# A change to a kernel

A Trainium2 kernel in raw Bass for eight cores. Each change is traced through the code before it is run; then its result is given, and at the end why.

## The inputs

From the reference program:

~~~python
kernel_name = 'mk_flamingo_gated_d1_seqx_r8_f29c62'
~~~

The reference program's inputs, by name, type and shape, before any split over the cores:

~~~text
x: float32 [16, 128, 128]
ctx_1024: float32 [16, 77, 128]
g_xattn: float32 [1]
g_ffn: float32 [1]
L0_xattn_Wq: float32 [128, 128]
L0_xattn_Wkv: float32 [128, 256]
L0_xattn_Wproj: float32 [128, 128]
L0_xattn_q_gamma: float32 [8]
L0_xattn_k_gamma: float32 [8]
L0_ffn_Wg: float32 [128, 8]
L0_ffn_bg: float32 [8]
L0_ffn_W1: float32 [8, 128, 512]
L0_ffn_b1: float32 [8, 512]
L0_ffn_W3: float32 [8, 128, 512]
L0_ffn_b3: float32 [8, 512]
L0_ffn_W2: float32 [8, 512, 128]
L0_ffn_b2: float32 [8, 128]
~~~

## The kernel

This version passes the check below. Parts that the changes do not touch are left out, as marked.

~~~python
import numpy as np
import concourse.bass as bass
from concourse import mybir
from concourse.alu_op_type import AluOpType as ALU
from contextlib import ExitStack
CORES = 8
BATCHES = 16
NB = BATCHES // CORES
P = 128
D = 128
T = NB * P
HEADS = 16
HD = D // HEADS
KEYS = 77
KP = KEYS + 1
FF = 512
EXPERTS = 8
FB = FF // P
UNITS = EXPERTS * FB
EW = 3 * FF
SLOT = 32
ROWG = P // SLOT
BLK = HEADS // ROWG
VPITCH = SLOT + HD
NK = NB * KEYS
LN_EPS, RMS_EPS, TOP_EPS = 1e-5, 1e-6, 1e-6
PAIRS = UNITS // 2
EP = FB // 2
LAG = 3
FFB = 4
NCH = 3
A_COLS = dict(wkv=2 * D, ctxT=NB * KP, wq=D, xT=T)
B_COLS = dict(gq=HD, gk=HD, bg=EXPERTS, iota=EXPERTS, wg=EXPERTS, b1=UNITS, b3=UNITS, b2=D,
              wp=D)
def places(cols):
    at, start = {}, 0
    for name, width in cols.items():
        at[name] = slice(start, start + width)
        start += width
    return at, start
A_AT, A_W = places(A_COLS)
B_AT, B_W = places(B_COLS)
XT_AT, WP_AT = A_AT["xT"].start, B_AT["wp"].start
PLAIN = (0, EXPERTS - 1)
SPLIT = EXPERTS - len(PLAIN)
POOL_FIRST = [(2, 1), (2, 2), (3, 0), (3, 1)]
POOL_LO = {2: [(4, 0)], 3: [(4, 1), (3, 2)], 4: [(5, 0)], 5: [(5, 1)], 6: [(6, 0)], 7: [(6, 1), (4, 2)], 8: [(5, 2)], 9: [(6, 2)]}
HB, LEAD = 4, 2
WARM = dict(on=5, sq=5, xn=4)
HOLD = dict(start=(2 * P,) * 3, norm=(4 * P, 4 * P, 2 * P))
FIRST_STEPS, STEPS = 6, 3
LOADS = [(1, 0), (1, 1), (0, 0), (0, 1), (0, 2), (1, 2)] + [(e, k) for e in range(2, EXPERTS) for k in range(NCH)]
AHEAD = 3
HELD = 6
ADDED = (6, 7, 9, 11, 13, 15)
def piece(k):
    return slice(k * FF, (k + 1) * FF)
def build(nc, in_a, in_b, in_g, in_w, c_rows, out):
    f32, f32r, u32 = mybir.dt.float32, mybir.dt.float32r, mybir.dt.uint32
    ACT, AX = mybir.ActivationFunctionType, mybir.AxisListType
    with ExitStack() as stack:
        def sb(name, shape, dt=f32):
            return stack.enter_context(nc.sbuf_tensor(name, shape, dt))
        def sem(name):
            return stack.enter_context(nc.semaphore(name))
# ... lines 66 to 69 left out
        bg, wg = (b_sb[:, B_AT[n]] for n in ("bg", "wg"))
# ... lines 71 to 75 left out
        w_raw = sb("w_raw", [P, EXPERTS, EW])
        w_hi, w_lo = sb("w_hi", [P, SPLIT, EW], f32r), sb("w_lo", [P, SPLIT, EW], f32r)
# ... lines 78 to 82 left out
        of_head, of_row, of_dim = sb("of_head", [P, HEADS]), sb("of_row", [P, BLK]), sb("of_dim", [P, HD])
# ... lines 84 to 87 left out
        ksq, kln, ky, kt, kg, kn = (sb(n, [P, NK]) for n in ("ksq", "kln", "ky", "kt", "kg", "kn"))
        early = sb("early", [P, 3, NB, P])
        xsq, qsq, qln = (early[:, i, :, :] for i in range(3))
        qy, qt, qg, qS = (sb(n, [P, NB, P]) for n in ("qy", "qt", "qg", "qS"))
        kbd = sb("kbd", [P, NB, BLK, KEYS])
        m_t, mS = sb("m_t", [P, NB, P]), sb("mS", [P, NB, P], f32r)
        va, ones = sb("va", [KEYS, NB, ROWG, BLK * VPITCH]), sb("ones", [KEYS, BLK * VPITCH])
        wide = sb("wide", [P, NB * ROWG, BLK * P])
        probs = wide[0:KEYS, :, :].rearrange("p (b r) t -> p b r t", b=NB)
        rden, oT = sb("rden", [P, NB, P]), sb("oT", [P, NB, P])
        wpg, wpc, wsum, wmean = sb("wpg", [P, D]), sb("wpc", [P, D]), sb("wsum", [P, 1]), sb("wmean", [P, 1])
        csq, xn = sb("csq", [P, NB, D + 1]), sb("xn", [P, NB, D])
        eps_root, neg_half = sb("eps_root", [P, 1]), sb("neg_half", [P, 1])
        csum, rx = sb("csum", [P, NB]), sb("rx", [P, NB])
        x2 = sb("x2", [P, NB, P])
        x2h, x2l = sb("x2h", [P, T], f32r), sb("x2l", [P, T], f32r)
        lg, ex, pr = (sb(n, [P, NB, EXPERTS]) for n in ("lg", "ex", "pr"))
        r4, s4 = sb("r4", [P, NB]), sb("s4", [P, NB])
        top, topi, topf = sb("top", [P, NB, 8]), sb("topi", [P, NB, 8], u32), sb("topf", [P, NB, 2])
        e12, cw = sb("e12", [P, NB, 2, EXPERTS]), sb("cw", [P, NB, EXPERTS])
        cT = sb("cT", [EXPERTS, T])
        cbc, hf = wide[:, 0:EXPERTS // 2, :].rearrange("p g (k t) -> p (g k) t", k=2), wide[:, EXPERTS // 2:EXPERTS // 2 + FFB, :]
        hh, hl = sb("hh", [P, HB, 2 * T], f32r), sb("hl", [P, HB, 2 * T], f32r)
        yt, acc = early[:, 0:2, :, :].rearrange("p e b t -> p e (b t)"), early[:, 2, :, :].rearrange("p b t -> p (b t)")
        bank = [stack.enter_context(nc.psum_tensor(f"bank{i}", [P, 512], f32)) for i in range(8)]
        cm_ps, xc_ps, q_ps, k_ps = bank[0][:, 0:D], bank[7][:, 0:T], [bank[1][:, 0:P], bank[2][:, 0:P]], bank[3][:, 0:NK]
        msq_ps, msk_ps, v_ps = [bank[4][:, 0:P], bank[5][:, 0:P]], bank[6][:, 0:NK], bank[0][0:KEYS, 0:T]
        max_ps = [[bank[3], bank[6], bank[4], bank[7]], [bank[5], bank[3], bank[6], bank[5]]]
        mT_ps = [bank[0][:, 0:P], bank[2][:, 0:P]]
        score = [[bank[1], bank[2], bank[4], bank[7]], [bank[5], bank[3], bank[6], bank[0]]]
        o_ps = [bank[1][:, 0:P], bank[4][:, 0:P]]
        den_ps = [bank[1][:, P:2 * P], bank[5][:, 0:P]]
        c_eps, c_ps = [bank[7][:, 0:D + 1], bank[2][:, 0:D + 1]], [bank[7][:, 0:D], bank[2][:, 0:D]]
        x2T_ps = [bank[6][:, 0:P], bank[7][:, 0:P]]
        lg_ps = bank[2][:, 0:NB * EXPERTS]
        cT_ps, acc_ps = bank[6][0:EXPERTS, T:2 * T], bank[3][:, 0:T]
# ... lines 124 to 126 left out
        y_ps = [bank[6 + e % 2][:, 0:T] for e in range(EXPERTS)]
        a_in, xT_in, b_in, wp_in, g_in, out_done = (
            sem(n) for n in ("a_in", "xT_in", "b_in", "wp_in", "g_in", "out_done"))
        w_in = [[sem(f"w_in{e}_{k}") for k in range(NCH)] for e in range(EXPERTS)]
        hi_done = [sem(f"hi_done{e}") for e in range(EXPERTS)]
        lo_done = [sem(f"lo_done{e}") for e in range(EXPERTS)]
        low_done = sem("low_done")
        init, one_done, id_done, half_done, mt_init, pool_init, center_done, head_done, row_done, pick_done, tanh_done = (
            sem(n) for n in ("init", "one_done", "id_done", "half_done", "mt_init", "pool_init", "center_done", "head_done", "row_done", "pick_done",
                             "tanh_done"))
        dve_step = sem("dve_step")
        cm_full, wc_done, k_full, xc_full, q_full, v_full = (
            sem(n) for n in ("cm_full", "wc_done", "k_full", "xc_full", "q_full", "v_full"))
        ksq_done, xsq_done, qsq_done, v_done = (sem(n) for n in ("ksq_done", "xsq_done", "qsq_done", "v_done"))
        msk_full, msq_full = sem("msk_full"), sem("msq_full")
        kln_done, ky_done, kt_done, kg_done, ku_done, kn_done, kbd_done = (
            sem(n) for n in ("kln_done", "ky_done", "kt_done", "kg_done", "ku_done", "kn_done", "kbd_done"))
        kbd1_done = sem("kbd1_done")
        qln_done, qy_done, qt_done, qg_done, qu_done, qS_done = (
            sem(n) for n in ("qln_done", "qy_done", "qt_done", "qg_done", "qu_done", "qS_done"))
        max_full, max_done = [sem(f"max_full{b}") for b in range(NB)], [sem(f"max_done{b}") for b in range(NB)]
        mT_full = sem("mT_full")
        mS_done, mS1_done = sem("mS_done"), sem("mS1_done")
        score_full, probs_done = sem("score_full"), sem("probs_done")
        den_full, o_full, rden_done, oT_done = (sem(n) for n in ("den_full", "o_full", "rden_done", "oT_done"))
        wpg_done, wpc_done = sem("wpg_done"), sem("wpc_done")
        c_full, csum_done, rx_done, xn_done, x2T_full, x2_done = (
            sem(n) for n in ("c_full", "csum_done", "rx_done", "xn_done", "x2T_full", "x2_done"))
        x2h_done, x2l_done, lg_full, lg_done, ex_done, route_step = (
            sem(n) for n in ("x2h_done", "x2l_done", "lg_full", "lg_done", "ex_done", "route_step"))
# ... lines 157 to 162 left out
        ROUTED = 12
        block = stack.enter_context(nc.Block())
        def nth(b, j):
            return b * ROWG + j
        def rows(r):
            return slice(SLOT * r, SLOT * (r + 1))
        def half(h):
            return slice(2 * SLOT * h, 2 * SLOT * (h + 1))
        def cols(i):
            return slice(P * i, P * (i + 1))
        def on_vector(t):
            return EP <= t < PAIRS - EP and t % 2 == 1
        def by_unit(t):
            return t < EP + LEAD
        def before(t):
            return t - 3 if t in (3, 4) else t - 2
        @block.sync
        def _(sp):
            sp.dma_start(a_sb[:, 0:XT_AT], in_a[:, 0:XT_AT]).then_inc(a_in, 16)
            sp.dma_start(a_sb[:, XT_AT:A_W], in_a[:, XT_AT:A_W]).then_inc(xT_in, 16)
            sp.dma_start(b_sb[:, :], in_b[:, 0:WP_AT]).then_inc(b_in, 16)
            for i in range(BLK):
                sp.dma_start(wp_sb[rows(i), :], in_b[:, WP_AT:B_W].rearrange("(r i d) c -> i r d c", r=ROWG, i=BLK)[i]
                             ).then_inc(wp_in, 16)
            for n, (e, k) in enumerate(LOADS):
                if n == HELD:
                    sp.wait_ge(probs_done, 1)
                if n >= AHEAD:
                    ahead_e, ahead_k = LOADS[n - AHEAD]
                    sp.wait_ge(w_in[ahead_e][ahead_k], 16)
                sp.dma_start(w_raw[:, e, piece(k)], in_w[e, :, piece(k)]).then_inc(w_in[e][k], 16)
            sp.wait_ge(cT_done, 1)
            sp.dma_start(c_rows, cT[:, :]).then_inc(rows_out, 16)
            sp.wait_ge(rows_out, 16)
            for e in range(EXPERTS):
                if e:
                    sp.wait_ge(c_in[e - 1], 16)
                sp.dma_start(cbc[:, e, :], c_rows[e:e + 1, :].to_broadcast([P, T])).then_inc(c_in[e], 16)
            sp.wait_ge(out_ready, NB)
            sp.dma_start(out, acc[:, :]).then_inc(out_done, 16)
            sp.wait_ge(out_done, 16)
        @block.gpsimd
        def _(pool):
            def split_lo(e, k):
                pool.wait_ge(hi_done[e], k + 1)
                s = piece(k)
                nc.gpsimd.tensor_tensor(w_lo[:, e - 1, s], w_raw[:, e, s], w_hi[:, e - 1, s].bitcast(f32),
                                        ALU.subtract).then_inc(lo_done[e], 1)
            nc.gpsimd.memset(ident, 1.0).then_inc(one_done, 1)
            pool.wait_ge(one_done, 1)
            nc.gpsimd.affine_select(ident, ident, [[-1, P]], ALU.is_equal, 0.0, base=0, channel_multiplier=1).then_inc(id_done, 1)
            nc.gpsimd.memset(neg_half[:, :], -0.5).then_inc(half_done, 1)
            nc.gpsimd.memset(m_t[:, :, :], 0.0).then_inc(mt_init, 1)
            nc.gpsimd.memset(va[:, :, :, :], 0.0).then_inc(pool_init, 1)
            nc.gpsimd.memset(ones[:, :], 0.0).then_inc(pool_init, 1)
            pool.wait_ge(pool_init, 2)
            nc.gpsimd.memset(ones[:, :].rearrange("p (i s) -> p i s", i=BLK)[:, :, 0:HD], 1.0).then_inc(pool_init, 1)
            pool.wait_ge(ky_done, 1)
            nc.gpsimd.tensor_tensor(kt[:, :], ky[:, :], ky[:, :], ALU.mult).then_inc(kt_done, 1)
            for b in range(NB):
                pool.wait_ge(qy_done, b + 1)
                nc.gpsimd.tensor_tensor(qt[:, b, :], qy[:, b, :], qy[:, b, :], ALU.mult).then_inc(qt_done, 1)
            pool.wait_ge(kbd_done, 1)
            nc.gpsimd.tensor_tensor(kbd[:, 1, :, :], kn[:, KEYS:NK].unsqueeze(1).to_broadcast([P, BLK, KEYS]),
                                    of_row[:, :].unsqueeze(2).to_broadcast([P, BLK, KEYS]), ALU.mult).then_inc(kbd1_done, 1)
            split_lo(2, 0)
            pool.wait_ge(half_done, 1)
            for b in range(NB):
                pool.wait_ge(csum_done, b + 1)
                nc.gpsimd.tensor_tensor(rx[:, b:b + 1], csum[:, b:b + 1], neg_half[:, :], ALU.pow).then_inc(rx_done, 1)
            pool.wait_ge(x2l_done, NB)
            for e, k in POOL_FIRST:
                split_lo(e, k)
            for t in range(EP, PAIRS - EP):
                if not on_vector(t):
                    if t >= HB + EP:
                        pool.wait_ge(down_done, t - HB + 1)
                    units = 1 if by_unit(t) else 2
                    for k in range(0, 2, units):
                        pool.wait_ge(hh_done, 2 * (t - EP) + k + units)
                        s = slice(k * T, (k + units) * T)
                        nc.gpsimd.tensor_tensor(hl[:, t % HB, s], hf[:, t % FFB, s], hh[:, t % HB, s].bitcast(f32),
                                                ALU.subtract).then_inc(hl_done, units)
                for e, k in POOL_LO.get(t, []):
                    split_lo(e, k)
        @block.scalar
        def _(act):
            act.dma_start(gates[:, :], in_g).then_inc(g_in, 16)
            nc.scalar.preload_act_table_set("exp_and_others")
            act.wait_ge(g_in, 16)
            nc.scalar.activation(gates[:, :], gates[:, :], ACT.Tanh).then_inc(tanh_done, 1)
            nc.scalar.preload_act_table_set("natural_log_exp_and_others")
            def split_hi(e, k):
                act.wait_ge(w_in[e][k], 16)
                s = piece(k)
                nc.scalar.copy(w_hi[:, e - 1, s], w_raw[:, e, s]).then_inc(hi_done[e], 1)
# ... lines 259 to 262 left out
            for b in range(NB):
                act.wait_ge(q_full, b + 1)
                nc.scalar.activation(qsq[:, b, :], q_ps[b], ACT.Square).then_inc(qsq_done, 1)
            act.wait_ge(init, 3)
            act.wait_ge(msk_full, 1)
            nc.scalar.activation(kln[:, :], msk_ps, ACT.Ln, bias=bias_k[:, 0:1]).then_inc(kln_done, 1)
            act.wait_ge(msq_full, 1)
            nc.scalar.activation(qln[:, 0, :], msq_ps[0], ACT.Ln, bias=bias_q[:, 0:1]).then_inc(qln_done, 1)
            act.wait_ge(kln_done, 1)
            nc.scalar.activation(ky[:, :], kln[:, :], ACT.Exp, scale=-0.5).then_inc(ky_done, 1)
            act.wait_ge(qln_done, 1)
            nc.scalar.activation(qy[:, 0, :], qln[:, 0, :], ACT.Exp, scale=-0.5).then_inc(qy_done, 1)
            act.wait_ge(msq_full, 2)
            nc.scalar.activation(qln[:, 1, :], msq_ps[1], ACT.Ln, bias=bias_q[:, 0:1]).then_inc(qln_done, 1)
            act.wait_ge(qln_done, 2)
            nc.scalar.activation(qy[:, 1, :], qln[:, 1, :], ACT.Exp, scale=-0.5).then_inc(qy_done, 1)
            act.wait_ge(pool_init, 1)
            act.wait_ge(v_full, 1)
            for b in range(NB):
                nc.scalar.copy(va[:, b, :, :].rearrange("p i (r s) -> p r i s", r=ROWG)[:, :, :, 0:HD],
                               v_ps[:, cols(b)].rearrange("p (r i d) -> p r i d", r=ROWG, i=BLK)).then_inc(v_done, 1)
            act.wait_ge(b_in, 16)
            def prob(b, r):
                act.wait_ge(score_full, nth(b, r) + 1)
                nc.scalar.activation(probs[:, b, r, :], score[b][r][0:KEYS, :], ACT.Exp).then_inc(probs_done, 1)
            def max_rows(h):
                act.wait_ge(mT_full, h + 1)
                nc.scalar.copy(mS[half(h), 0, :], mT_ps[0][half(h), :]).then_inc(mS_done, 1)
            max_rows(0)
            prob(0, 0)
            max_rows(1)
            for r in range(1, ROWG):
                prob(0, r)
            for r in range(ROWG):
                prob(1, r)
            def square(b):
                act.wait_ge(c_full, b + 1)
                nc.scalar.activation(csq[:, b, :], c_eps[b], ACT.Square, accum_out=csum[:, b:b + 1]).then_inc(csum_done, 1)
            def x2_high(b):
                act.wait_ge(x2_done, b + 1)
                nc.scalar.copy(x2h[:, cols(b)], x2[:, b, :]).then_inc(x2h_done, 1)
            split_hi(2, 0)
            split_hi(2, 1)
            square(0)
            split_hi(2, 2)
            square(1)
            split_hi(3, 0)
            x2_high(0)
            x2_high(1)
            split_hi(3, 1)
            split_hi(3, 2)
            act.wait_ge(lg_done, 1)
            nc.scalar.activation(ex[:, :, :], lg[:, :, :], ACT.Exp).then_inc(ex_done, 1)
            nc.scalar.preload_act_table_set("silu_and_others")
            def silu(t):
                act.wait_ge(up_full, t + 1)
                if FFB <= t < FFB + EP:
                    act.wait_ge(down_done, t - FFB + 1)
                elif t >= FFB:
                    if on_vector(t - FFB):
                        act.wait_ge(h_done, 2 * (t - FFB) + 2)
                    else:
                        act.wait_ge(hl_done, t - FFB - EP + 2)
                for k in range(2):
                    nc.scalar.activation(hf[:, t % FFB, k * T:(k + 1) * T], up[t][:, k * T:(k + 1) * T], ACT.Silu,
                                         bias=b1[:, 2 * t + k:2 * t + k + 1]).then_inc(silu_done, 1)
            def high(t):
                if t >= HB + EP:
                    act.wait_ge(down_done, t - HB + 1)
                units = 1 if by_unit(t) and not on_vector(t) else 2
                for k in range(0, 2, units):
                    act.wait_ge(h_done, 2 * t + k + units)
                    s = slice(k * T, (k + units) * T)
                    nc.scalar.copy(hh[:, t % HB, s], gate[t][:, s] if on_vector(t) else hf[:, t % FFB, s]
                                   ).then_inc(hh_done, units)
# ... lines 338 to 348 left out
        def _(dve):
            ve = nc.vector
            steps = [0]
            def link(ins):
                steps[0] += 1
                ins.then_inc(dve_step, 1)
                dve.wait_ge(dve_step, steps[0])
            def hold():
                return ve.memset(pad[:, :], 0.0)
# ... lines 358 to 389 left out
            def scale_q(b):
                dve.wait_ge(qy_done, b + 1)
                ve.scalar_tensor_tensor(out=qg[:, b, :], in0=q_ps[b], scalar=-0.5, in1=qy[:, b, :],
                                        op0=ALU.mult, op1=ALU.mult).then_inc(qg_done, 1)
            def refine_q(b):
                dve.wait_ge(qt_done, b + 1)
                ve.scalar_tensor_tensor(out=msq_ps[b], in0=msq_ps[b], scalar=RMS_EPS * LN_EPS, in1=qt[:, b, :],
                                        op0=ALU.add, op1=ALU.mult).then_inc(qu_done, 1)
            def finish_q(b):
                dve.wait_ge(qg_done, b + 1)
                dve.wait_ge(qu_done, b + 1)
                ve.scalar_tensor_tensor(out=qS[:, b, :], in0=msq_ps[b], scalar=-3.0, in1=qg[:, b, :],
                                        op0=ALU.add, op1=ALU.mult).then_inc(qS_done, 1)
# ... lines 403 to 412 left out
            ve.scalar_tensor_tensor(out=kn[:, :], in0=msk_ps, scalar=-3.0, in1=kg[:, :],
                                    op0=ALU.add, op1=ALU.mult).then_inc(kn_done, 1)
            finish_q(0)
            dve.wait_ge(kn_done, 1)
            ve.tensor_tensor(kbd[:, 0, :, :], kn[:, 0:KEYS].unsqueeze(1).to_broadcast([P, BLK, KEYS]),
                             of_row[:, :].unsqueeze(2).to_broadcast([P, BLK, KEYS]), ALU.mult).then_inc(kbd_done, 1)
            scale_q(1)
            refine_q(1)
            finish_q(1)
            dve.wait_ge(mt_init, 1)
            def largest(b, r):
                dve.wait_ge(max_full[b], r + 1)
                ve.tensor_reduce(m_t[:, b, SLOT * r:SLOT * r + BLK],
                                 max_ps[b][r][:, 0:BLK * KEYS].rearrange("p (i t) -> p i t", i=BLK),
                                 AX.X, ALU.max, negate=True).then_inc(max_done[b], 1)
            largest(0, 0)
            largest(0, 1)
            largest(1, 0)
            largest(0, 2)
            largest(0, 3)
            for r in range(1, ROWG):
                largest(1, r)
            dve.wait_ge(mT_full, 3)
            ve.tensor_copy(mS[:, 1, :], mT_ps[1]).then_inc(mS1_done, 1)
            def divide(b):
                dve.wait_ge(den_full, b + 1)
                if b == 0:
                    dve.wait_ge(o_full, 1)
                ve.reciprocal(rden[:, b, :], den_ps[b]).then_inc(rden_done, 1)
                dve.wait_ge(rden_done, b + 1)
                dve.wait_ge(o_full, b + 1)
                ve.tensor_tensor(oT[:, b, :], o_ps[b], rden[:, b, :], ALU.mult).then_inc(oT_done, 1)
            def hi(e):
                for k in range(NCH):
                    dve.wait_ge(w_in[e][k], 16)
                    ve.tensor_copy(w_hi[:, e - 1, piece(k)], w_raw[:, e, piece(k)]).then_inc(hi_done[e], 1)
            hi(1)
            for k in range(NCH):
                dve.wait_ge(hi_done[1], k + 1)
                ve.tensor_tensor(w_lo[:, 0, piece(k)], w_raw[:, 1, piece(k)], w_hi[:, 0, piece(k)].bitcast(f32),
                                 ALU.subtract).then_inc(lo_done[1], 1)
            divide(0)
            divide(1)
            def normed(b):
                dve.wait_ge(rx_done, b + 1)
                ve.tensor_scalar(xn[:, b, :], c_ps[b], rx[:, b:b + 1], float(D) ** 0.5, ALU.mult, ALU.mult).then_inc(xn_done, 1)
            def x2_copy(b):
                dve.wait_ge(x2T_full, b + 1)
                ve.tensor_copy(x2[:, b, :], x2T_ps[b]).then_inc(x2_done, 1)
            def x2_low(b):
                dve.wait_ge(x2h_done, b + 1)
                ve.tensor_tensor(x2l[:, cols(b)], x2T_ps[b], x2h[:, cols(b)].bitcast(f32),
                                 ALU.subtract).then_inc(x2l_done, 1)
            normed(0)
            x2_copy(0)
            normed(1)
            x2_copy(1)
            x2_low(0)
            x2_low(1)
            dve.wait_ge(lg_full, NB)
            link(ve.tensor_tensor(lg[:, :, :], lg_ps.rearrange("p (b e) -> p b e", b=NB),
                                  bg.unsqueeze(1).to_broadcast([P, NB, EXPERTS]), ALU.add))
            link(ve.tensor_reduce(r4[:, :], lg[:, :, :], AX.X, ALU.max))
            ve.tensor_tensor(lg[:, :, :], lg[:, :, :], r4[:, :].unsqueeze(2).to_broadcast([P, NB, EXPERTS]),
                             ALU.subtract).then_inc(lg_done, 1)
            routed = [0]
            def route(ins):
                routed[0] += 1
                ins.then_inc(route_step, 1)
            def wide(ap, n):
                return ap.unsqueeze(2).to_broadcast([P, NB, n])
            def each_batch(op):
                hold()
                for b in range(NB):
                    ins = op(b)
                return ins
            def after_exp():
                dve.wait_ge(ex_done, 1)
                return ve.tensor_reduce(s4[:, :], ex[:, :, :], AX.X, ALU.add)
            pairs = [P, NB, 2, EXPERTS]
# ... lines 493 to 511 left out
            def router_steps(n):
                for _ in range(min(n, len(router))):
                    if routed[0]:
                        dve.wait_ge(route_step, routed[0])
                    route(router.pop(0)())
            def hidden(t):
                dve.wait_ge(gate_full, t + 1)
                for k in range(2):
                    dve.wait_ge(silu_done, 2 * t + k + 1)
                    s = slice(k * T, (k + 1) * T)
                    ve.scalar_tensor_tensor(out=gate[t][:, s] if on_vector(t) else hf[:, t % FFB, s], in0=gate[t][:, s],
                                            scalar=b3[:, 2 * t + k:2 * t + k + 1], in1=hf[:, t % FFB, s],
                                            op0=ALU.add, op1=ALU.mult).then_inc(h_done, 1)
                router_steps(STEPS)
            def low(t):
                dve.wait_ge(hh_done, 2 * (t - EP) + 2)
                if t >= HB + EP:
                    dve.wait_ge(down_done, t - HB + 1)
                ve.tensor_tensor(hl[:, t % HB, :], gate[t][:, :], hh[:, t % HB, :].bitcast(f32),
                                 ALU.subtract).then_inc(low_done, 1)
            def weigh_last():
                dve.wait_ge(down_done, PAIRS)
                dve.wait_ge(acc_done, EXPERTS - 2)
                dve.wait_ge(c_in[EXPERTS - 1], 16)
                last, halves = (EXPERTS - 1) % 2, [cols(b) for b in range(NB)]
                for s in halves:
                    ve.tensor_tensor(yt[:, last, s], y_ps[-1][:, s], cbc[:, EXPERTS - 1, s],
                                     ALU.mult).then_inc(y_read, 1)
                dve.wait_ge(acc_done, EXPERTS - 1)
                for b, s in enumerate(halves):
                    dve.wait_ge(y_read, EXPERTS + b)
                    ve.tensor_tensor(acc[:, s], acc[:, s], yt[:, last, s], ALU.add).then_inc(out_ready, 1)
            def weigh(e):
                dve.wait_ge(down_done, EP * (e + 1))
                dve.wait_ge(c_in[e], 16)
                if e >= 2:
                    dve.wait_ge(acc_done, e - 1)
                ve.tensor_tensor(yt[:, e % 2, :], y_ps[e], cbc[:, e, :],
                                 ALU.mult).then_inc(y_read, 1)
            def add(e):
                dve.wait_ge(y_read, e + 1)
                if e == 0:
                    dve.wait_ge(base_full, 1)
                else:
                    dve.wait_ge(acc_done, e)
                ve.tensor_tensor(acc_ps if e < EXPERTS - 2 else acc[:, :], acc_ps, yt[:, e % 2, :],
                                 ALU.add).then_inc(acc_done, 1)
            router_steps(FIRST_STEPS)
            for t in range(PAIRS):
                hidden(t)
                if on_vector(t - 1):
                    low(t - 1)
                if t in ADDED:
                    weigh(ADDED.index(t))
# ... lines 566 to 570 left out
        def _(pe):
            def three(dst, a_hi, a_lo, b_hi, b_lo, start=True, stop=True):
                nc.tensor.matmul(dst, a_hi, b_hi, start=start, stop=False)
                nc.tensor.matmul(dst, a_lo, b_hi, start=False, stop=False)
                return nc.tensor.matmul(dst, a_hi, b_lo, start=False, stop=stop)
            def mm(dst, a, b, start=True, stop=True, **more):
                return nc.tensor.matmul(dst, a, b, start=start, stop=stop, **more)
            def warm(n, into):
                for _ in range(n):
                    nc.tensor.matmul(into[:, 0:2 * P], filler[:, 0:P], filler[:, 0:2 * P], start=True, stop=True)
            def hold(widths, into):
                for w in widths:
                    mm(into[:, 0:w], filler[:, 0:P].bitcast(f32), filler[:, 0:w].bitcast(f32))
# ... lines 584 to 595 left out
            pe.wait_ge(ksq_done, 1)
            mm(msk_ps, head_w[:, :], ksq[:, :]).then_inc(msk_full, 1)
            pe.wait_ge(xsq_done, 1)
            for b in range(NB):
                mm(msq_ps[b], eps_w[:, :], xsq[:, b, :], stop=False)
                pe.wait_ge(qsq_done, b + 1)
                mm(msq_ps[b], head_w[:, :], qsq[:, b, :], start=False).then_inc(msq_full, 1)
            for b in range(NB):
                ins = mm(v_ps[:, cols(b)], ctxT[:, b, :], wkv[:, D:2 * D])
            ins.then_inc(v_full, 1)
            hold(HOLD["norm"], bank[7])
            def largest(b, r):
                mm(max_ps[b][r][:, 0:BLK * KEYS], qS[rows(r), b, :],
                   kbd[rows(r), b, :, :].rearrange("p i t -> p (i t)")).then_inc(max_full[b], 1)
            def turn_half(h):
                seen = slice(0, 2 * SLOT * (h + 1))
                nc.tensor.transpose(mT_ps[0][seen, :], m_t[:, 0, seen], ident).then_inc(mT_full, 1)
            def scores(b, groups):
                for i in range(BLK):
                    for r in groups:
                        mm(score[b][r][0:KEYS, cols(i)], kbd[rows(r), b, i, :], qS[rows(r), b, :],
                           start=(i == 0), stop=False, skip_group_check=True)
            def less_max(b, groups):
                for i in range(BLK):
                    for r in groups:
                        ins = mm(score[b][r][0:KEYS, cols(i)],
                                 pick[rows(r), i:i + 1].to_broadcast([SLOT, KEYS]), mS[rows(r), b, :],
                                 start=False, stop=True, skip_group_check=True)
                        if i == BLK - 1:
                            ins.then_inc(score_full, 1)
            def weighted(b, r):
                for i in range(BLK):
                    ins = mm(o_ps[b][rows(i), :], va[:, b, i, rows(r)], probs[:, b, r, cols(i)],
                             start=(r == 0), stop=(r == ROWG - 1), skip_group_check=True)
                if r == ROWG - 1:
                    ins.then_inc(o_full, 1)
            def summed(b, r):
                for i in range(BLK):
                    ins = mm(den_ps[b][rows(i), :], ones[:, rows(r)], probs[:, b, r, cols(i)],
                             start=(r == 0 and b == 1), stop=(r == ROWG - 1), skip_group_check=True)
                if r == ROWG - 1:
                    ins.then_inc(den_full, 1)
            def centered(b):
                mm(c_ps[b], xT[:, cols(b)], center[:, :], stop=False, skip_group_check=True)
                mm(c_eps[b][:, D:D + 1], mean_w[:, :], eps_root[:, :], start=False, skip_group_check=True)
            def attended(b):
                pe.wait_ge(oT_done, b + 1)
                pe.wait_ge(wpc_done, 1)
                mm(c_ps[b], oT[:, b, :], wpc[:, :], start=False, skip_group_check=True).then_inc(c_full, 1)
            def turn_x2(b):
                pe.wait_ge(xn_done, b + 1)
                nc.tensor.transpose(x2T_ps[b], xn[:, b, :], ident).then_inc(x2T_full, 1)
            def logits(b):
                pe.wait_ge(x2_done, b + 1)
                mm(lg_ps[:, b * EXPERTS:(b + 1) * EXPERTS], x2[:, b, :], wg).then_inc(lg_full, 1)
            pe.wait_ge(kbd_done, 1)
            pe.wait_ge(qS_done, 1)
            for r in range(ROWG):
                largest(0, r)
            pe.wait_ge(kbd1_done, 1)
            pe.wait_ge(qS_done, 2)
            largest(1, 0)
            scores(0, (0, 1))
            pe.wait_ge(v_done, NB)
            pe.wait_ge(max_done[0], 2)
            turn_half(0)
            pe.wait_ge(max_done[1], 1)
            for r in range(1, ROWG):
                largest(1, r)
            pe.wait_ge(pick_done, 1)
            pe.wait_ge(mS_done, 1)
            less_max(0, (0, 1))
            pe.wait_ge(max_done[0], ROWG)
            turn_half(1)
            scores(0, (2, 3))
            pe.wait_ge(mS_done, 2)
            less_max(0, (2, 3))
            pe.wait_ge(pool_init, 3)
            pe.wait_ge(probs_done, 1)
            weighted(0, 0)
            summed(0, 0)
            pe.wait_ge(probs_done, 2)
            pe.wait_ge(max_done[1], ROWG)
            nc.tensor.transpose(mT_ps[1], m_t[:, 1, :], ident).then_inc(mT_full, 1)
            scores(1, range(ROWG))
            pe.wait_ge(mS1_done, 1)
            less_max(1, range(ROWG))
            for r in range(1, ROWG):
                pe.wait_ge(probs_done, r + 1)
                weighted(0, r)
                summed(0, r)
            for r in range(ROWG):
                pe.wait_ge(probs_done, nth(1, r) + 1)
                summed(1, r)
                weighted(1, r)
# ... lines 691 to 702 left out
            def first_pair(t, b):
                for k in range(2):
                    pe.wait_ge(w_in[0][k], 16)
                pe.wait_ge(x2_done, b + 1)
                for m, (dst, full) in enumerate(((up[t], up_full), (gate[t], gate_full))):
                    for k in range(2):
                        c = m * FF + (2 * t + k) * P
                        ins = mm(dst[:, k * T + b * P:k * T + (b + 1) * P], w_raw[:, 0, c:c + P], x2[:, b, :])
                    if b == NB - 1:
                        ins.then_inc(full, 1)
            first_pair(0, 0)
            turn_x2(1)
            first_pair(1, 0)
            logits(0)
            first_pair(0, 1)
            logits(1)
            first_pair(1, 1)
            def up_gate(t):
                e = t // EP
                if t == PAIRS - EP:
                    for k in range(2):
                        pe.wait_ge(w_in[e][k], 16)
                if t == EP:
                    pe.wait_ge(x2h_done, NB)
                    pe.wait_ge(x2l_done, NB)
                    pe.wait_ge(lg_done, 1)
                if t % EP == 0 and e not in PLAIN:
                    pe.wait_ge(hi_done[e], 2)
                    pe.wait_ge(lo_done[e], 2)
                for m, (dst, full) in enumerate(((up[t], up_full), (gate[t], gate_full))):
                    if m == 0 and t > 2:
                        pe.wait_ge(silu_done, 2 * before(t) + 2)
                    elif m == 1 and on_vector(t - 3):
                        pe.wait_ge(low_done, (t - 3 - EP) // 2 + 1)
                    elif m == 1 and t > 2:
                        pe.wait_ge(h_done, 2 * (t - 3) + 2)
                    for k in range(2):
                        c = m * FF + (2 * (t % EP) + k) * P
                        if e in PLAIN:
                            ins = mm(dst[:, k * T:(k + 1) * T], w_raw[:, e, c:c + P],
                                     x2[:, :, :].rearrange("p b t -> p (b t)"))
                        else:
                            ins = three(dst[:, k * T:(k + 1) * T], w_hi[:, e - 1, c:c + P], w_lo[:, e - 1, c:c + P],
                                        x2h[:, :], x2l[:, :])
                    ins.then_inc(full, 1)
            def down(t):
                e = t // EP
                if t % EP == 0 and e in PLAIN:
                    pe.wait_ge(w_in[e][2], 16)
                elif t % EP == 0:
                    pe.wait_ge(hi_done[e], NCH)
                    pe.wait_ge(lo_done[e], NCH)
                if t % EP == 0 and e >= 2:
                    pe.wait_ge(y_read, e - 1)
                for k in range(2):
                    f = 2 * (t % EP) + k
                    c, s = 2 * FF + f * P, slice(k * T, (k + 1) * T)
# ... lines 760 to 763 left out
                    if on_vector(t):
                        pe.wait_ge(low_done, (t - EP) // 2 + 1)
                    else:
                        pe.wait_ge(hl_done, t - EP + (k + 1 if by_unit(t) else 2))
                    ins = three(y_ps[e], w_hi[:, e - 1, c:c + P], w_lo[:, e - 1, c:c + P],
                                hh[:, t % HB, s], hl[:, t % HB, s], start=(f == 0), stop=(f == FB - 1))
# ... lines 770 to 784 left out
_PROGRAM = {}
def program():
    if "nc" not in _PROGRAM:
        nc = bass.Bass("TRN2", target_bir_lowering=False)
        f32 = mybir.dt.float32
        shapes = {"in_a": (P, A_W), "in_b": (P, B_W), "in_g": (P, 2), "in_w": (EXPERTS, P, EW)}
        args = [nc.dram_tensor(n, s, f32, kind="ExternalInput").ap() for n, s in shapes.items()]
        c_rows = nc.dram_tensor("c_rows", (EXPERTS, T), f32, kind="Internal").ap()
        out = nc.dram_tensor("out_T", (D, T), f32, kind="ExternalOutput").ap()
        build(nc, *args, c_rows, out)
        _PROGRAM["nc"] = nc
    return _PROGRAM["nc"]
# ... lines 797 to 800 left out
    def rows(a, n=P):
        return np.repeat(np.asarray(a).reshape(1, -1), n, axis=0)
    def tall(a):
        a = np.asarray(a)
        return np.concatenate([a, np.zeros((P - a.shape[0], a.shape[1]), np.float32)], axis=0)
    def blocks(a):
        return np.asarray(a).reshape(UNITS, P).T
    def turned(a):
        return a.transpose(2, 0, 1).reshape(D, -1)
# ... lines 810 to 831 left out
~~~

## The check

Each version is built for the chip and then run in the instruction-level simulator with its race detector on. The run must end, and the outputs must be finite and agree with the reference within bounds. A version can fail by a data race, a semaphore race, a deadlock, NaN or inf, wrong values, a read of memory that it has not written, or a refusal by the build. The simulator fills memory that was never written with NaN and refuses most reads of bytes that still belong to an earlier tile.

## Change 1, to the kernel above

~~~diff
--- before.py
+++ after.py
@@ -1,3 +1,4 @@
+import math
 import numpy as np
 import concourse.bass as bass
 from concourse import mybir
@@ -43,15 +44,14 @@
 XT_AT, WP_AT = A_AT["xT"].start, B_AT["wp"].start
 PLAIN = (0, EXPERTS - 1)
 SPLIT = EXPERTS - len(PLAIN)
-POOL_FIRST = [(2, 1), (2, 2), (3, 0), (3, 1)]
+POOL_FIRST = [(2, 2), (3, 0), (3, 1)]
 POOL_LO = {2: [(4, 0)], 3: [(4, 1), (3, 2)], 4: [(5, 0)], 5: [(5, 1)], 6: [(6, 0)], 7: [(6, 1), (4, 2)], 8: [(5, 2)], 9: [(6, 2)]}
 HB, LEAD = 4, 2
 WARM = dict(on=5, sq=5, xn=4)
 HOLD = dict(start=(2 * P,) * 3, norm=(4 * P, 4 * P, 2 * P))
-FIRST_STEPS, STEPS = 6, 3
+STEPS = 3
 LOADS = [(1, 0), (1, 1), (0, 0), (0, 1), (0, 2), (1, 2)] + [(e, k) for e in range(2, EXPERTS) for k in range(NCH)]
 AHEAD = 3
-HELD = 6
 ADDED = (6, 7, 9, 11, 13, 15)
 def piece(k):
     return slice(k * FF, (k + 1) * FF)
@@ -97,7 +97,7 @@
         rden, oT = sb("rden", [P, NB, P]), sb("oT", [P, NB, P])
         wpg, wpc, wsum, wmean = sb("wpg", [P, D]), sb("wpc", [P, D]), sb("wsum", [P, 1]), sb("wmean", [P, 1])
         csq, xn = sb("csq", [P, NB, D + 1]), sb("xn", [P, NB, D])
-        eps_root, neg_half = sb("eps_root", [P, 1]), sb("neg_half", [P, 1])
+        eps_root, neg_half, euler = sb("eps_root", [P, 1]), sb("neg_half", [P, 1]), sb("euler", [P, NB * EXPERTS])
         csum, rx = sb("csum", [P, NB]), sb("rx", [P, NB])
         x2 = sb("x2", [P, NB, P])
         x2h, x2l = sb("x2h", [P, T], f32r), sb("x2l", [P, T], f32r)
@@ -108,13 +108,14 @@
         cT = sb("cT", [EXPERTS, T])
         cbc, hf = wide[:, 0:EXPERTS // 2, :].rearrange("p g (k t) -> p (g k) t", k=2), wide[:, EXPERTS // 2:EXPERTS // 2 + FFB, :]
         hh, hl = sb("hh", [P, HB, 2 * T], f32r), sb("hl", [P, HB, 2 * T], f32r)
+        q_blk = sb("q_blk", [P, NB, BLK, P])
         yt, acc = early[:, 0:2, :, :].rearrange("p e b t -> p e (b t)"), early[:, 2, :, :].rearrange("p b t -> p (b t)")
         bank = [stack.enter_context(nc.psum_tensor(f"bank{i}", [P, 512], f32)) for i in range(8)]
         cm_ps, xc_ps, q_ps, k_ps = bank[0][:, 0:D], bank[7][:, 0:T], [bank[1][:, 0:P], bank[2][:, 0:P]], bank[3][:, 0:NK]
         msq_ps, msk_ps, v_ps = [bank[4][:, 0:P], bank[5][:, 0:P]], bank[6][:, 0:NK], bank[0][0:KEYS, 0:T]
-        max_ps = [[bank[3], bank[6], bank[4], bank[7]], [bank[5], bank[3], bank[6], bank[5]]]
-        mT_ps = [bank[0][:, 0:P], bank[2][:, 0:P]]
-        score = [[bank[1], bank[2], bank[4], bank[7]], [bank[5], bank[3], bank[6], bank[0]]]
+        max_ps = [[bank[3], bank[6], bank[4], bank[7]], [bank[5], bank[3], bank[6], bank[2]]]
+        mT_ps = [bank[2][:, 0:P], bank[0][:, 0:P]]
+        score = [[bank[1], bank[0], bank[4], bank[7]], [bank[5], bank[3], bank[6], bank[2]]]
         o_ps = [bank[1][:, 0:P], bank[4][:, 0:P]]
         den_ps = [bank[1][:, P:2 * P], bank[5][:, 0:P]]
         c_eps, c_ps = [bank[7][:, 0:D + 1], bank[2][:, 0:D + 1]], [bank[7][:, 0:D], bank[2][:, 0:D]]
@@ -130,9 +131,9 @@
         w_in = [[sem(f"w_in{e}_{k}") for k in range(NCH)] for e in range(EXPERTS)]
         hi_done = [sem(f"hi_done{e}") for e in range(EXPERTS)]
         lo_done = [sem(f"lo_done{e}") for e in range(EXPERTS)]
-        low_done = sem("low_done")
-        init, one_done, id_done, half_done, mt_init, pool_init, center_done, head_done, row_done, pick_done, tanh_done = (
-            sem(n) for n in ("init", "one_done", "id_done", "half_done", "mt_init", "pool_init", "center_done", "head_done", "row_done", "pick_done",
+        low_done, hi1_done = sem("low_done"), sem("hi1_done")
+        init, one_done, id_done, half_done, euler_done, mt_init, pool_init, center_done, head_done, row_done, pick_done, tanh_done = (
+            sem(n) for n in ("init", "one_done", "id_done", "half_done", "euler_done", "mt_init", "pool_init", "center_done", "head_done", "row_done", "pick_done",
                              "tanh_done"))
         dve_step = sem("dve_step")
         cm_full, wc_done, k_full, xc_full, q_full, v_full = (
@@ -141,7 +142,7 @@
         msk_full, msq_full = sem("msk_full"), sem("msq_full")
         kln_done, ky_done, kt_done, kg_done, ku_done, kn_done, kbd_done = (
             sem(n) for n in ("kln_done", "ky_done", "kt_done", "kg_done", "ku_done", "kn_done", "kbd_done"))
-        kbd1_done = sem("kbd1_done")
+        kbd1_done, qb_done = sem("kbd1_done"), [sem(f"qb_done{b}") for b in range(NB)]
         qln_done, qy_done, qt_done, qg_done, qu_done, qS_done = (
             sem(n) for n in ("qln_done", "qy_done", "qt_done", "qg_done", "qu_done", "qS_done"))
         max_full, max_done = [sem(f"max_full{b}") for b in range(NB)], [sem(f"max_done{b}") for b in range(NB)]
@@ -185,8 +186,6 @@
                 sp.dma_start(wp_sb[rows(i), :], in_b[:, WP_AT:B_W].rearrange("(r i d) c -> i r d c", r=ROWG, i=BLK)[i]
                              ).then_inc(wp_in, 16)
             for n, (e, k) in enumerate(LOADS):
-                if n == HELD:
-                    sp.wait_ge(probs_done, 1)
                 if n >= AHEAD:
                     ahead_e, ahead_k = LOADS[n - AHEAD]
                     sp.wait_ge(w_in[ahead_e][ahead_k], 16)
@@ -204,7 +203,10 @@
         @block.gpsimd
         def _(pool):
             def split_lo(e, k):
-                pool.wait_ge(hi_done[e], k + 1)
+                if e == 1 and k > 0:
+                    pool.wait_ge(hi1_done, k)
+                else:
+                    pool.wait_ge(hi_done[e], k + 1)
                 s = piece(k)
                 nc.gpsimd.tensor_tensor(w_lo[:, e - 1, s], w_raw[:, e, s], w_hi[:, e - 1, s].bitcast(f32),
                                         ALU.subtract).then_inc(lo_done[e], 1)
@@ -212,6 +214,7 @@
             pool.wait_ge(one_done, 1)
             nc.gpsimd.affine_select(ident, ident, [[-1, P]], ALU.is_equal, 0.0, base=0, channel_multiplier=1).then_inc(id_done, 1)
             nc.gpsimd.memset(neg_half[:, :], -0.5).then_inc(half_done, 1)
+            nc.gpsimd.memset(euler[:, :], math.e).then_inc(euler_done, 1)
             nc.gpsimd.memset(m_t[:, :, :], 0.0).then_inc(mt_init, 1)
             nc.gpsimd.memset(va[:, :, :, :], 0.0).then_inc(pool_init, 1)
             nc.gpsimd.memset(ones[:, :], 0.0).then_inc(pool_init, 1)
@@ -225,12 +228,18 @@
             pool.wait_ge(kbd_done, 1)
             nc.gpsimd.tensor_tensor(kbd[:, 1, :, :], kn[:, KEYS:NK].unsqueeze(1).to_broadcast([P, BLK, KEYS]),
                                     of_row[:, :].unsqueeze(2).to_broadcast([P, BLK, KEYS]), ALU.mult).then_inc(kbd1_done, 1)
-            split_lo(2, 0)
+            for k in range(NCH):
+                split_lo(1, k)
             pool.wait_ge(half_done, 1)
             for b in range(NB):
                 pool.wait_ge(csum_done, b + 1)
                 nc.gpsimd.tensor_tensor(rx[:, b:b + 1], csum[:, b:b + 1], neg_half[:, :], ALU.pow).then_inc(rx_done, 1)
-            pool.wait_ge(x2l_done, NB)
+            for k in range(2):
+                split_lo(2, k)
+            pool.wait_ge(euler_done, 1)
+            pool.wait_ge(lg_done, 1)
+            nc.gpsimd.tensor_tensor(ex[:, :, :].rearrange("p b e -> p (b e)"), euler[:, :],
+                                    lg[:, :, :].rearrange("p b e -> p (b e)"), ALU.pow).then_inc(ex_done, 1)
             for e, k in POOL_FIRST:
                 split_lo(e, k)
             for t in range(EP, PAIRS - EP):
@@ -281,13 +290,20 @@
             for b in range(NB):
                 nc.scalar.copy(va[:, b, :, :].rearrange("p i (r s) -> p r i s", r=ROWG)[:, :, :, 0:HD],
                                v_ps[:, cols(b)].rearrange("p (r i d) -> p r i d", r=ROWG, i=BLK)).then_inc(v_done, 1)
-            act.wait_ge(b_in, 16)
+            act.wait_ge(row_done, 1)
+            def spread(b):
+                act.wait_ge(qS_done, b + 1)
+                for i in range(BLK):
+                    nc.scalar.activation(q_blk[:, b, i, :], qS[:, b, :], ACT.Copy, scale=of_row[:, i:i + 1]).then_inc(qb_done[b], 1)
             def prob(b, r):
                 act.wait_ge(score_full, nth(b, r) + 1)
                 nc.scalar.activation(probs[:, b, r, :], score[b][r][0:KEYS, :], ACT.Exp).then_inc(probs_done, 1)
             def max_rows(h):
                 act.wait_ge(mT_full, h + 1)
                 nc.scalar.copy(mS[half(h), 0, :], mT_ps[0][half(h), :]).then_inc(mS_done, 1)
+            spread(0)
+            split_hi(1, 0)
+            spread(1)
             max_rows(0)
             prob(0, 0)
             max_rows(1)
@@ -295,25 +311,23 @@
                 prob(0, r)
             for r in range(ROWG):
                 prob(1, r)
+            nc.scalar.preload_act_table_set("silu_and_others")
             def square(b):
                 act.wait_ge(c_full, b + 1)
                 nc.scalar.activation(csq[:, b, :], c_eps[b], ACT.Square, accum_out=csum[:, b:b + 1]).then_inc(csum_done, 1)
             def x2_high(b):
                 act.wait_ge(x2_done, b + 1)
                 nc.scalar.copy(x2h[:, cols(b)], x2[:, b, :]).then_inc(x2h_done, 1)
+            square(0)
             split_hi(2, 0)
+            square(1)
             split_hi(2, 1)
-            square(0)
+            x2_high(0)
             split_hi(2, 2)
-            square(1)
-            split_hi(3, 0)
-            x2_high(0)
             x2_high(1)
-            split_hi(3, 1)
-            split_hi(3, 2)
-            act.wait_ge(lg_done, 1)
-            nc.scalar.activation(ex[:, :, :], lg[:, :, :], ACT.Exp).then_inc(ex_done, 1)
-            nc.scalar.preload_act_table_set("silu_and_others")
+            for k in range(NCH):
+                split_hi(3, k)
+            act.wait_ge(b_in, 16)
             def silu(t):
                 act.wait_ge(up_full, t + 1)
                 if FFB <= t < FFB + EP:
@@ -425,13 +439,9 @@
                 ve.tensor_reduce(m_t[:, b, SLOT * r:SLOT * r + BLK],
                                  max_ps[b][r][:, 0:BLK * KEYS].rearrange("p (i t) -> p i t", i=BLK),
                                  AX.X, ALU.max, negate=True).then_inc(max_done[b], 1)
-            largest(0, 0)
-            largest(0, 1)
-            largest(1, 0)
-            largest(0, 2)
-            largest(0, 3)
-            for r in range(1, ROWG):
-                largest(1, r)
+            for b in range(NB):
+                for r in range(ROWG):
+                    largest(b, r)
             dve.wait_ge(mT_full, 3)
             ve.tensor_copy(mS[:, 1, :], mT_ps[1]).then_inc(mS1_done, 1)
             def divide(b):
@@ -442,15 +452,9 @@
                 dve.wait_ge(rden_done, b + 1)
                 dve.wait_ge(o_full, b + 1)
                 ve.tensor_tensor(oT[:, b, :], o_ps[b], rden[:, b, :], ALU.mult).then_inc(oT_done, 1)
-            def hi(e):
-                for k in range(NCH):
-                    dve.wait_ge(w_in[e][k], 16)
-                    ve.tensor_copy(w_hi[:, e - 1, piece(k)], w_raw[:, e, piece(k)]).then_inc(hi_done[e], 1)
-            hi(1)
-            for k in range(NCH):
-                dve.wait_ge(hi_done[1], k + 1)
-                ve.tensor_tensor(w_lo[:, 0, piece(k)], w_raw[:, 1, piece(k)], w_hi[:, 0, piece(k)].bitcast(f32),
-                                 ALU.subtract).then_inc(lo_done[1], 1)
+            for k in range(1, NCH):
+                dve.wait_ge(w_in[1][k], 16)
+                ve.tensor_copy(w_hi[:, 0, piece(k)], w_raw[:, 1, piece(k)]).then_inc(hi1_done, 1)
             divide(0)
             divide(1)
             def normed(b):
@@ -470,10 +474,10 @@
             x2_low(0)
             x2_low(1)
             dve.wait_ge(lg_full, NB)
-            link(ve.tensor_tensor(lg[:, :, :], lg_ps.rearrange("p (b e) -> p b e", b=NB),
-                                  bg.unsqueeze(1).to_broadcast([P, NB, EXPERTS]), ALU.add))
-            link(ve.tensor_reduce(r4[:, :], lg[:, :, :], AX.X, ALU.max))
-            ve.tensor_tensor(lg[:, :, :], lg[:, :, :], r4[:, :].unsqueeze(2).to_broadcast([P, NB, EXPERTS]),
+            in_bank = lg_ps.rearrange("p (b e) -> p b e", b=NB)
+            link(ve.tensor_tensor(in_bank, in_bank, bg.unsqueeze(1).to_broadcast([P, NB, EXPERTS]), ALU.add))
+            link(ve.tensor_reduce(r4[:, :], in_bank, AX.X, ALU.max))
+            ve.tensor_tensor(lg[:, :, :], in_bank, r4[:, :].unsqueeze(2).to_broadcast([P, NB, EXPERTS]),
                              ALU.subtract).then_inc(lg_done, 1)
             routed = [0]
             def route(ins):
@@ -556,7 +560,6 @@
                     dve.wait_ge(acc_done, e)
                 ve.tensor_tensor(acc_ps if e < EXPERTS - 2 else acc[:, :], acc_ps, yt[:, e % 2, :],
                                  ALU.add).then_inc(acc_done, 1)
-            router_steps(FIRST_STEPS)
             for t in range(PAIRS):
                 hidden(t)
                 if on_vector(t - 1):
@@ -611,10 +614,11 @@
                 seen = slice(0, 2 * SLOT * (h + 1))
                 nc.tensor.transpose(mT_ps[0][seen, :], m_t[:, 0, seen], ident).then_inc(mT_full, 1)
             def scores(b, groups):
-                for i in range(BLK):
-                    for r in groups:
-                        mm(score[b][r][0:KEYS, cols(i)], kbd[rows(r), b, i, :], qS[rows(r), b, :],
-                           start=(i == 0), stop=False, skip_group_check=True)
+                pe.wait_ge(qb_done[b], BLK)
+                for r in groups:
+                    mm(score[b][r][0:KEYS, :], kn[rows(r), b * KEYS:(b + 1) * KEYS],
+                       q_blk[rows(r), b, :, :].rearrange("p i t -> p (i t)"),
+                       stop=False, skip_group_check=True)
             def less_max(b, groups):
                 for i in range(BLK):
                     for r in groups:
@@ -652,15 +656,13 @@
             pe.wait_ge(qS_done, 1)
             for r in range(ROWG):
                 largest(0, r)
+            pe.wait_ge(v_done, NB)
+            scores(0, (0, 1))
+            pe.wait_ge(max_done[0], 2)
+            pe.wait_ge(qS_done, 2)
+            turn_half(0)
             pe.wait_ge(kbd1_done, 1)
-            pe.wait_ge(qS_done, 2)
-            largest(1, 0)
-            scores(0, (0, 1))
-            pe.wait_ge(v_done, NB)
-            pe.wait_ge(max_done[0], 2)
-            turn_half(0)
-            pe.wait_ge(max_done[1], 1)
-            for r in range(1, ROWG):
+            for r in range(ROWG - 1):
                 largest(1, r)
             pe.wait_ge(pick_done, 1)
             pe.wait_ge(mS_done, 1)
@@ -669,6 +671,7 @@
             turn_half(1)
             scores(0, (2, 3))
             pe.wait_ge(mS_done, 2)
+            largest(1, ROWG - 1)
             less_max(0, (2, 3))
             pe.wait_ge(pool_init, 3)
             pe.wait_ge(probs_done, 1)
@@ -714,8 +717,9 @@
             turn_x2(1)
             first_pair(1, 0)
             logits(0)
+            pe.wait_ge(x2_done, NB)
+            logits(1)
             first_pair(0, 1)
-            logits(1)
             first_pair(1, 1)
             def up_gate(t):
                 e = t // EP
@@ -727,7 +731,9 @@
                     pe.wait_ge(x2l_done, NB)
                     pe.wait_ge(lg_done, 1)
                 if t % EP == 0 and e not in PLAIN:
-                    pe.wait_ge(hi_done[e], 2)
+                    pe.wait_ge(hi_done[e], 1 if e == 1 else 2)
+                    if e == 1:
+                        pe.wait_ge(hi1_done, 1)
                     pe.wait_ge(lo_done[e], 2)
                 for m, (dst, full) in enumerate(((up[t], up_full), (gate[t], gate_full))):
                     if m == 0 and t > 2:
@@ -750,7 +756,10 @@
                 if t % EP == 0 and e in PLAIN:
                     pe.wait_ge(w_in[e][2], 16)
                 elif t % EP == 0:
-                    pe.wait_ge(hi_done[e], NCH)
+                    if e == 1:
+                        pe.wait_ge(hi1_done, NCH - 1)
+                    else:
+                        pe.wait_ge(hi_done[e], NCH)
                     pe.wait_ge(lo_done[e], NCH)
                 if t % EP == 0 and e >= 2:
                     pe.wait_ge(y_read, e - 1)
~~~

### Trace

1. The hunks, in order.
 - Constants: `math` import; `POOL_FIRST` loses (2, 1); `FIRST_STEPS` and `HELD` go.
 - New SBUF: `euler` [128, 16] and `q_blk` [128, 2, 4, 128], f32.
 - Banks: `max_ps[1][3]` moves 5→2; `mT_ps` becomes banks 2, 0; `score[0][1]` 2→0; `score[1][3]` 0→2.
 - Semaphores: `hi1_done`, `euler_done`, `qb_done[b]`.
 - SP: the `probs_done` hold on loads goes.
 - Pool: `euler` memset, `split_lo(1, k)`, `split_lo(2, 0..1)` later, `ex` by pow, no `x2l_done` wait.
 - ACT: `spread`, `split_hi(1, 0)`, earlier silu preload, reordered splits, no Exp into `ex`, `b_in` wait later.
 - DVE: `largest` order, two `w_hi` copies on `hi1_done`, logits worked in PSUM, first router call gone.
 - PE: `scores` as one matmul per group, order of `largest`, `scores` and `logits`, new expert-1 waits.

2. Space and operands. `q_blk` adds 2·4·128·4 = 4096 B per partition, `euler` 64 B. The printed large buffers are `w_raw` 49152, `w_hi` and `w_lo` 36864 each, `wide` 16384, `hh` and `hl` 8192 each, 155648 B in all; the rest are each smaller, and with the growth the total stays under the limit of about 208 KiB.

3. Does the new `scores` compute the same thing? Before, each block i used `kbd = kn * of_row[:, i]` against `qS`. Now `kn[rows(r), b*KEYS:(b+1)*KEYS]` is [32, 77] and `q_blk[rows(r), b]` is [32, 512], holding `qS * of_row[:, i]` in column block i. The product is equal. 512 fp32 columns are exactly one 2 KiB bank. `start` defaults to True in `mm`, so the bits are cleared and set over all 512 columns; `less_max` then adds with `start=False`. The Trainium skill's PSUM page says a matmul without `first_mm` accumulates where the bit is set, which holds for every column here.

4. Who writes `q_blk` and `kn` first? `spread(b)` waits `qS_done, b + 1` and increments `qb_done[b]` four times; `scores` waits `qb_done[b], BLK` = 4. `kn` reaches PE through `kn_done` on DVE, then `kbd_done`, which PE waits. `of_row` is guarded by `act.wait_ge(row_done, 1)`; its producer is in left-out lines. Copy with a [128, 1] scale is an ordinary ACTIVATE pointer operand.

5. Bank 0. `v_ps` is read by ACT into `va`; PE has `pe.wait_ge(v_done, NB)` before `scores(0, (0, 1))`. `prob(0, 1)` is the second increment of `probs_done`; the transpose into `mT_ps[1]` follows `pe.wait_ge(probs_done, 2)`. DVE reads it after `mT_full` 3. No printed PE write into bank 0 comes between there and `mS1_done`.

6. Bank 2. It first holds `q_ps[1]`: ACT's square is waited through `qsq_done` 2, and DVE's `scale_q(1)` precedes `finish_q(1)`, so `pe.wait_ge(qS_done, 2)` before `turn_half(0)` covers both. `max_rows(0)` gives `mS_done` 1, waited before `turn_half(1)`; `max_rows(1)` gives 2, waited before `largest(1, 3)` writes the bank. DVE's reduction is `max_done[1]` = 4, waited before `scores(1)`. `prob(1, 3)` is `probs_done` 8, waited by the last trip of the PE loop. `centered(1)`, which uses `c_ps[1]` in bank 2, is called only in lines after that loop, so it too is ordered.

7. The other banks. `largest(1, 0)` takes bank 5 after `qS_done` 2 frees `msq_ps[1]`. `largest(1, 1)` and `(1, 2)` take banks 3 and 6, last read by `largest(0, 0)` and `(0, 1)` and covered by `max_done[0]` 2. `scores(0, (2, 3))` takes banks 4 and 7 after `max_done[0]` 4. Different row tiles in flight always name different banks: 1/0, 4/7, and 5/3/6/2.

8. Can the attention order lock? `largest(1, 3)` needs `mS_done` 2, so ACT must pass `prob(0, 0)`, needing `score_full` 1. `less_max(0, (0, 1))` is issued earlier and needs `mS_done` 1, from `max_rows(0)`, from `turn_half(0)`, from `max_done[0]` 2. `max_rows(1)` needs `turn_half(1)`, which needs `max_done[0]` 4; DVE now does all four batch-0 reductions first. The chain runs forward only.

9. Expert 1 counts. ACT brings `hi_done[1]` to 1; DVE brings `hi1_done` to 2. Pool waits `hi_done[1]` ≥ 1, then `hi1_done` ≥ 1 and ≥ 2, which match chunks 0, 1, 2. PE's `up_gate` waits 1, 1 and `lo_done` 2; `down` waits `hi1_done` 2 and `lo_done` 3. Each semaphore has one incrementing engine. Expert 2's low chunks now come as 0, 1 before pow and 2 after; expert 3 keeps 0, 1, then 2 at t = 3.

10. Could Pool block a producer? `split_lo(1, 2)` waits DVE after `mS1_done`, whose needs (`kbd1_done`, `pool_init` 3) Pool has already met. `rx(0)` needs only `square(0)`. `rx(1)` needs `square(1)`, after `split_hi(2, 0)`, which waits a weight DMA alone. Pow waits `lg_done`, reached through PE, DVE and ACT without Pool's later splits. ACT's `x2_high` waits follow both squares, so `rx` can proceed.

11. `ex`: base `euler`, exponent `lg` ≤ 0, the same argument order as `csum` to `neg_half`. All operands are SBUF, legal for Pool. DVE's `after_exp` still waits `ex_done` 1. The logits in PSUM use one PSUM input and one SBUF input per instruction, fp32 output, with `link` waits between dependent operations. PE waits `lg_done` before `up_gate(2)`. `first_pair(0, 0)` already ran while bank 2 held unread `c_ps[1]`, so pair 0's destinations are elsewhere.

12. Removed waits. `w_raw` has its own slot per expert, so loads need no `probs_done`. `cbc` overlays `probs`, but its DMA follows `cT_done`. `b1` is first used in `silu`, after the moved `b_in` wait. Pool's `x2l_done` protected no operand of its splits. As for the earlier silu table, only Square and copies run in between; the Trainium skill says the back end places a load wherever one is needed.

13. Router timing. Twelve steps now finish after `hidden(3)` rather than `hidden(1)`. Would PE wait for them before `up_gate(3)`? The transpose site is in left-out lines. It shares bank 6 with `y_ps[0]`, and a transpose clears the bank's bits, so a site inside expert 0's accumulation is excluded; a site after `down(1)` comes behind `up_gate(3)` if the lead is two pairs. That remains the unseen risk. `weigh(0)` at t = 6 comes after step 12 in either case.

14. Weighing. No printed line yields a fault. The riskiest new access is bank 2's chain from `q_ps[1]` to `score[1][3]`, closed by `qS_done` 2, `mS_done` 2, `max_done[1]` 4 and `probs_done` 8. The residual risk is a deadlock at the hidden `cT` site. A pass is the forecast.

Verdict before the run: it passes the check (chance of passing: 83 in 100).

### Result

The version passed the check.

## Why change 1 passed

A near version failed with a data race:

~~~text
PsumBankConflict: PSUM bank conflict (core 0): PE WRITE(bank2) and the earlier DVE READ(bank2) both use PSUM bank 2, partitions 0-31, and nothing orders them: the earlier instruction is DVE instruction #28 and engine PE is only synchronized with DVE instructions through #27.
Prior Instruction I-454 : DVE TensorScalarPtr out=[dt.float32@qg_set+128:[[256, 128], [1, 128]]] in=[dt.float32@bank2_set:[[512, 128], [1, 128]], -0.5, dt.float32@qy_set+128:[[256, 128], [1, 128]]] op0=AluOpType.mult reverse0=False op1=AluOpType.mult reverse1=False apply_transpose=False is_tensor_scalar_addr=False is_scalar_tensor_tensor=True is_tensor_tensor_scan=False negate_second_output=False  update:S[qg_done]++1
[cut]
~~~

From that version to this one:

~~~diff
--- before.py
+++ after.py
@@ -114,7 +114,7 @@
         cm_ps, xc_ps, q_ps, k_ps = bank[0][:, 0:D], bank[7][:, 0:T], [bank[1][:, 0:P], bank[2][:, 0:P]], bank[3][:, 0:NK]
         msq_ps, msk_ps, v_ps = [bank[4][:, 0:P], bank[5][:, 0:P]], bank[6][:, 0:NK], bank[0][0:KEYS, 0:T]
-        max_ps = [[bank[3], bank[6], bank[4], bank[7]], [bank[5], bank[3], bank[6], bank[0]]]
-        mT_ps = [bank[0][:, 0:P], bank[2][:, 0:P]]
-        score = [[bank[1], bank[2], bank[4], bank[7]], [bank[5], bank[3], bank[6], bank[0]]]
+        max_ps = [[bank[3], bank[6], bank[4], bank[7]], [bank[5], bank[3], bank[6], bank[2]]]
+        mT_ps = [bank[2][:, 0:P], bank[0][:, 0:P]]
+        score = [[bank[1], bank[0], bank[4], bank[7]], [bank[5], bank[3], bank[6], bank[2]]]
         o_ps = [bank[1][:, 0:P], bank[4][:, 0:P]]
         den_ps = [bank[1][:, P:2 * P], bank[5][:, 0:P]]
@@ -657,10 +657,10 @@
             for r in range(ROWG):
                 largest(0, r)
+            pe.wait_ge(v_done, NB)
             scores(0, (0, 1))
-            pe.wait_ge(v_done, NB)
             pe.wait_ge(max_done[0], 2)
+            pe.wait_ge(qS_done, 2)
             turn_half(0)
             pe.wait_ge(kbd1_done, 1)
-            pe.wait_ge(qS_done, 2)
             for r in range(ROWG - 1):
                 largest(1, r)
~~~

The place that could most easily break is PSUM bank 2. It first holds `q_ps[1]`, which DVE reads in `scale_q(1)`, and PE then reuses the bank.

In the near version `score[0][1]` was `bank[2]`, and `scores(0, (0, 1))` ran before `pe.wait_ge(qS_done, 2)`. The message names a PE write to bank 2 against a DVE read of bank 2, with output `qg_set+128` and update `qg_done`. That read is `scale_q(1)`. The writing PE instruction is cut off, but the printed code leaves only one: `pe.wait_ge(kbd_done, 1)` covers DVE up to the instruction just before `scale_q(1)`, and the r = 1 matmul of `scores(0, (0, 1))` is the only PE write to bank 2 between that wait and `pe.wait_ge(max_done[0], 2)`.

Here `score[0][1]` is `bank[0]`, freed by `pe.wait_ge(v_done, NB)`, now placed before `scores`. Bank 2 is first rewritten by `turn_half(0)`, after `pe.wait_ge(qS_done, 2)`. `finish_q(1)` waits `qg_done` 2 and then raises `qS_done` to 2, so that read has completed.

In the kernel before change 1 `score[0][1]` was also `bank[2]`, and that was safe because `pe.wait_ge(qS_done, 2)` stood before `scores(0, (0, 1))`.

The rule comes from the message, and the Trainium skill's PSUM page agrees: two engines on one bank and quadrant must be ordered, even at different addresses.

The trace in hindsight. The forecast was right. Steps 5 and 6 decided it: bank 0 is closed by `v_done`, and bank 2 by `qS_done` 2, `mS_done` 2, `max_done[1]` 4 and `probs_done` 8. Those counts recompute correctly.

Step 7 holds. The score and max groups in flight name different banks. `weighted` and `summed` do reuse one bank for successive r values, but `rows(r)` there selects columns of `va` and `ones`; every r contracts over the same 77 key partitions, so these are not different row tiles. Step 11 is wrong in one phrase: the `tensor_reduce` over `in_bank` has a PSUM input and no SBUF input, which is still legal.

Step 13 rested on the unseen `cT` site; the pass settles that doubt for the simulator. Steps 4 and 6 also leaned on left-out lines, for the writer of `of_row` and the call of `centered(1)`. A chip run is not run.

To carry over. When a change moves score or max tiles to other PSUM banks and reorders the matmuls, list each bank's last reader on every engine and check that a wait covering that reader's completion precedes the new first write.
